# Attention block: per-half hand-offs for the weighted-value sum, the value projection and the output projection

A Trainium2 kernel in raw Bass, reviewed for correctness before it was run.

## The reference

~~~python
import numpy as np
import jax
import jax.numpy as jnp
def _softmax(x, axis=-1):
    return jax.nn.softmax(x, axis=axis)
def _gelu(x):
    return jax.nn.gelu(x, approximate=True)
def _silu(x):
    return jax.nn.silu(x)
def _sigmoid(x):
    return jax.nn.sigmoid(x)
def _layernorm(x, axis=-1, eps=1e-05):
    m = jnp.mean(x, axis=axis, keepdims=True)
    v = jnp.var(x, axis=axis, keepdims=True)
    return (x - m) / jnp.sqrt(v + eps)
def _scatter_add(tgt, idx, src, axis=0):
    return tgt.at[idx].add(src)
def _segment_sum(src, seg, n):
    return jax.ops.segment_sum(src, seg, n)
kernel_name = 'mk_seq_preln_d1_jaxref_r4_537309'
def setup_inputs(seed: int=0):
    np.random.seed(seed)
    _w = jnp.asarray
    def _L0_attn_setup():
        import jax, jax.numpy as jnp
        import numpy as np
        B, T, E, H = (2, 512, 256, 16)
        D = E // H
        key = jax.random.key(seed)
        k = jax.random.split(key, 6)
        return {'x': jax.random.normal(k[0], (B, T, E), dtype=jnp.float32), 'w_att_val': jax.random.normal(k[1], (H, D, D), dtype=jnp.float32) * (6.0 / D) ** 0.5, 'wv_w': jax.random.normal(k[2], (E, E), dtype=jnp.float32) * E ** (-0.5), 'wv_b': jnp.zeros((E,), dtype=jnp.float32), 'out_w': jax.random.normal(k[3], (E, E), dtype=jnp.float32) * E ** (-0.5), 'out_b': jnp.zeros((E,), dtype=jnp.float32)}
    _L0_attn_in = _L0_attn_setup()
    def _L0_ffn_setup():
        import jax, jax.numpy as jnp
        import numpy as np
        BLOCK = 16
        _GRID = jnp.array([0.0, 0.5, 1.0, 1.5, 2.0, 3.0, 4.0, 6.0], dtype=jnp.float32)
        _MID = jnp.array([0.25, 0.75, 1.25, 1.75, 2.5, 3.5, 5.0], dtype=jnp.float32)
        def fp4_quant_dequant(x):
            shape = x.shape
            xb = x.reshape(shape[:-1] + (shape[-1] // BLOCK, BLOCK))
            scale = jnp.max(jnp.abs(xb), axis=-1, keepdims=True) / 6.0
            scale = jnp.maximum(scale, jnp.float32(1e-12))
            xn = xb / scale
            idx = jnp.searchsorted(_MID, jnp.abs(xn))
            q = _GRID[idx] * jnp.sign(xn) * scale
            return q.reshape(shape)
        def fp4_linear(x, w):
            xq = fp4_quant_dequant(x)
            wq = fp4_quant_dequant(w)
            return jnp.einsum('bsk,nk->bsn', xq, wq)
        key = jax.random.key(seed)
        k1, k2, k3, k4 = jax.random.split(key, 4)
        H, I = (256, 704)
        x = jax.random.normal(k1, (4, 1024, H), dtype=jnp.float32)
        w_gate = jax.random.normal(k2, (I, H), dtype=jnp.float32) * 0.02
        w_up = jax.random.normal(k3, (I, H), dtype=jnp.float32) * 0.02
        w_down = jax.random.normal(k4, (H, I), dtype=jnp.float32) * 0.02
        return {'x': x, 'w_gate': w_gate, 'w_up': w_up, 'w_down': w_down}
    _L0_ffn_in = _L0_ffn_setup()
    _d = {'L0_attn_x': _L0_attn_in['x'], 'L0_attn_w_att_val': _L0_attn_in['w_att_val'], 'L0_attn_wv_w': _L0_attn_in['wv_w'], 'L0_attn_wv_b': _L0_attn_in['wv_b'], 'L0_attn_out_w': _L0_attn_in['out_w'], 'L0_attn_out_b': _L0_attn_in['out_b'], 'L0_ffn_w_gate': _L0_ffn_in['w_gate'], 'L0_ffn_w_up': _L0_ffn_in['w_up'], 'L0_ffn_w_down': _L0_ffn_in['w_down']}
    _x0 = _d['L0_attn_x']
    _d['L0_attn_x'] = jax.random.normal(jax.random.fold_in(jax.random.key(seed), 1), (16, 512, 256), dtype=_x0.dtype)
    del _x0
    return _d
def reference(L0_attn_x, L0_attn_w_att_val, L0_attn_wv_w, L0_attn_wv_b, L0_attn_out_w, L0_attn_out_b, L0_ffn_w_gate, L0_ffn_w_up, L0_ffn_w_down):
    def _L0_attn_ref(x, w_att_val, wv_w, wv_b, out_w, out_b):
        import jax, jax.numpy as jnp
        import numpy as np
        B, T, E, H = (2, 512, 256, 16)
        D = E // H
        b, t, e = x.shape
        h, d, _ = w_att_val.shape
        x_h = x.reshape(b, t, h, d).transpose(0, 2, 1, 3)
        xw = jnp.einsum('bhtd,hde->bhte', x_h, w_att_val)
        att = jnp.einsum('bhte,bhse->bhts', xw, x_h) / jnp.sqrt(jnp.asarray(d, x.dtype))
        att = jax.nn.softmax(att, axis=-1)
        vx = x @ wv_w.T + wv_b
        vx = vx.reshape(b, t, h, d).transpose(0, 2, 1, 3)
        o = jnp.einsum('bhts,bhsd->bhtd', att, vx)
        o = o.transpose(0, 2, 1, 3).reshape(b, t, e)
        return o @ out_w.T + out_b
    def _L0_ffn_ref(x, w_gate, w_up, w_down):
        import jax, jax.numpy as jnp
        import numpy as np
        BLOCK = 16
        _GRID = jnp.array([0.0, 0.5, 1.0, 1.5, 2.0, 3.0, 4.0, 6.0], dtype=jnp.float32)
        _MID = jnp.array([0.25, 0.75, 1.25, 1.75, 2.5, 3.5, 5.0], dtype=jnp.float32)
        def fp4_quant_dequant(x):
            shape = x.shape
            xb = x.reshape(shape[:-1] + (shape[-1] // BLOCK, BLOCK))
            scale = jnp.max(jnp.abs(xb), axis=-1, keepdims=True) / 6.0
            scale = jnp.maximum(scale, jnp.float32(1e-12))
            xn = xb / scale
            idx = jnp.searchsorted(_MID, jnp.abs(xn))
            q = _GRID[idx] * jnp.sign(xn) * scale
            return q.reshape(shape)
        def fp4_linear(x, w):
            xq = fp4_quant_dequant(x)
            wq = fp4_quant_dequant(w)
            return jnp.einsum('bsk,nk->bsn', xq, wq)
        gate = fp4_linear(x, w_gate)
        y = fp4_linear(x, w_up)
        h = jax.nn.silu(gate) * y
        return fp4_linear(h, w_down)
    x = L0_attn_x
    x = x + _L0_attn_ref(_layernorm(x, axis=-1), L0_attn_w_att_val, L0_attn_wv_w, L0_attn_wv_b, L0_attn_out_w, L0_attn_out_b)
    x = x + _L0_ffn_ref(_layernorm(x, axis=-1), L0_ffn_w_gate, L0_ffn_w_up, L0_ffn_w_down)
    return x
_drawn_inputs = setup_inputs
def setup_inputs(seed=0):
    import zlib
    import numpy as np
    out = dict(_drawn_inputs(seed))
    spreads = {'L0_attn_wv_b': (0.0, 0.1), 'L0_attn_out_b': (0.0, 0.1)}
    factors = {}
    for name, (base, spread) in spreads.items():
        noise = np.random.default_rng([zlib.crc32(name.encode()), seed]).standard_normal(out[name].shape)
        drawn = base * np.exp(spread * noise) if base else spread * noise
        out[name] = jnp.asarray(drawn.astype(out[name].dtype))
    for name, factor in factors.items():
        out[name] = (out[name] * factor).astype(out[name].dtype)
    return out
~~~

## The kernel before

This version passed the check below.

Parts that the change does not touch are left out, as marked.

~~~python
import concourse.bass as bass
from concourse import mybir
from contextlib import ExitStack
F32 = mybir.dt.float32
F32R = mybir.dt.float32r
ALU = mybir.AluOpType
ACT = mybir.ActivationFunctionType
AX = mybir.AxisListType
P = 128
B, T, E = 16, 512, 256
H, D = 16, 16
I = 704
TT = T // P
TILES = B * TT
HALVES = E // P
HH = H // HALVES
QUAD = 4
QUADS = H // QUAD
PAIRS = 2
ROWS = 2
BLK = 16
VW = 32
KM = 4 * D
STORES = (4 + 2) * 16
SLABS = 2 * I // P * HALVES + HALVES * ((I + P - 1) // P)
UNIT = 3
UNITS = B - 2
FK = [(k * P, min(P, I - k * P)) for k in range((I + P - 1) // P)]
CH = I // 2
SHIFT_MIN = 2.0 ** 22 + 2
TIE_DOWN = 1.0 - 2.0 ** -22
SCALE_MIN = 1e-12
EPS = 1e-5
# ... lines 34 to 37 left out
def normalized(dve, xn_row, x_row, mean, rstd):
    return dve.tensor_scalar(xn_row.rearrange("p (a d h) -> p a d h", d=D, h=HH),
                             x_row.rearrange("p o (a h d) -> p (o a) d h", d=D, h=HH),
                             mean, rstd, ALU.subtract, ALU.mult)
def wait(eng, semaphore, count):
    if not (isinstance(count, int) and count <= 0):
        eng.wait_ge(semaphore, count)
# ... lines 45 to 52 left out
def build(nc, x, w_att, wv_w, wv_b, out_w, out_b, w_gate, w_up, w_down, out):
    def dram(name, shape, dt):
        return nc.dram_tensor(name, shape, dt, kind="Internal").ap()
# ... lines 56 to 61 left out
    with whole:
        def sb(name, shape, dt=F32, ctx=whole):
            return ctx.enter_context(nc.sbuf_tensor(name, shape, dt))
# ... lines 65 to 76 left out
        sems = {n: whole.enter_context(nc.semaphore(n)) for n in
# ... lines 78 to 116 left out
def first_block(nc, ctx, x, w_att, wv_w, wv_b, out_w, out_b,
                xn, splits, v_dense, stats, mean_var, rstd, minus_half, eps, ident, x_all, out_T, out_bias,
                x_rows, q_rows, sems, qw_cols, vw_T, v_bias, q_stack, x_stack):
    def sb(name, shape, dt=F32):
        return ctx.enter_context(nc.sbuf_tensor(name, shape, dt))
    def pb(name, shape):
        return ctx.enter_context(nc.psum_tensor(name, shape, F32))
    def sem(name):
        return ctx.enter_context(nc.semaphore(name))
# ... lines 126 to 147 left out
    TURNS = [([vw_dh[:, n, a * P:(a + 1) * P] for a in range(HALVES) for n in range(HALVES)],
# ... lines 149 to 151 left out
    with nc.Block() as block:
        @block.sync
        def _(sp):
            def load_x(at, n, loaded):
                sp.dma_start(x_all[:, at * TT:(at + n) * TT, :],
                             x[at:at + n].rearrange("b (s p) e -> p (b s) e", p=P)).then_inc(loaded, 16)
            def store(a, dst, rows):
                for k, t in enumerate(rows):
# ... lines 160 to 162 left out
            sp.dma_start(vw[:, :, :], wv_w.rearrange("(n p) e -> p n e", p=P)).then_inc(vw_loaded, 16)
            sp.dma_start(v_bias[:, :], wv_b.partition_broadcast(P)).then_inc(bias_loaded, 16)
            load_x(1, 1, x_second)
            sp.dma_start(ow[:, :, :], out_w.rearrange("(n p) e -> p n e", p=P)).then_inc(ow_loaded, 16)
# ... lines 167 to 177 left out
        def _(pool):
# ... lines 179 to 190 left out
            for d in range(2):
                pool.wait_ge(mv_done, TT * (d + 1))
                wait(pool, xn_done, TT * d)
                pool.tensor_tensor(rstd[:, :], mean_var[:, :, 1], eps[:, :], ALU.add).then_inc(rstd_base, 1)
                pool.wait_ge(rstd_base, d + 1)
                pool.tensor_tensor(rstd[:, :], rstd[:, :], minus_half[:, :], ALU.pow).then_inc(rstd_done, 1)
        @block.scalar
        def _(act):
            def move(n):
# ... lines 200 to 205 left out
                elif dst.shape[1] != len(src):
                    bank = bank.rearrange("p (a n) t -> p a (n t)", a=dst.shape[1])
                act.activation(dst, bank, ACT.Copy).then_inc(moved, 1)
            act.wait_ge(qw_zero, 1)
            for k in range(HH):
# ... lines 211 to 249 left out
        def _(dve):
            def statistics(d):
                wait(dve, mv_done, TT * d)
                for s in range(TT):
                    dve.bn_stats(stats[:, s, :], x_all[:, d * TT + s:d * TT + s + 1, :]).then_inc(bn_done, 1)
            def aggregate(d):
                dve.wait_ge(bn_done, TT * (d + 1))
                wait(dve, xn_done, TT * d)
                for s in range(TT):
                    dve.bn_aggr(mean_var[:, s, :], stats[:, s, :]).then_inc(mv_done, 1)
# ... lines 260 to 293 left out
            for a in range(2):
                dve.wait_ge(v_made, a + 1)
                dve.tensor_tensor(v_dense[:, 2 * a:2 * a + 2, :], v_bank[a][:, :, :],
                                  v_bias[:, :].unsqueeze(1).broadcast_to([P, 2, E]), ALU.add).then_inc(v_done, 1)
def attention_block(nc, ctx, x, max_rows, w_gate, w_up, w_down, slabs, slabs_kept,
                    xn, splits, v_dense, stats, mean_var, rstd, minus_half, eps, ident,
                    x_all, out_T, out_bias, x_rows, q_rows, sems,
                    qw_cols, vw_T, v_bias, q_stack, x_stack):
    def sb(name, shape, dt=F32):
        return ctx.enter_context(nc.sbuf_tensor(name, shape, dt))
    def pb(name, shape):
        return ctx.enter_context(nc.psum_tensor(name, shape, F32))
    def sem(name):
        return ctx.enter_context(nc.semaphore(name))
# ... lines 308 to 314 left out
    probs = [sb(f"probs{j}", [P, QUAD, T]) for j in range(TT)]
    pv_rows = [sb(f"pv_rows{u}", [P, T]) for u in range(2)]
    pv_more = sb("pv_more", [P, T])
    o_rows = sb("o_rows", [P, TT, E])
    o_T = [sb(f"o_T{a}", [P, T]) for a in range(HALVES)]
# ... lines 320 to 325 left out
    tie_down = sb("tie_down", [P, 1])
    scores = [pb(f"scores{k}", [P, T]) for k in range(QUAD)]
    ring = [pb(f"ring{k}", [P, T]) for k in range(4)]
    stack_loaded = [sems[f"stack_loaded{g}"] for g in range(QUADS)]
    max_loaded = [sem(f"max_loaded{g}") for g in range(QUADS)]
    bn_done, mv_done, rstd_base, rstd_done, xn_done, xh_done, qh_done = (
        sems[n] for n in ("bn_done", "mv_done", "rstd_base", "rstd_done", "xn_done", "xh_done",
                          "qh_done"))
    stored = [sems[f"stored{a}"] for a in range(HALVES)]
    x_loaded, ffn_loaded = sem("x_loaded"), sem("ffn_loaded")
    STACK = ROWS * 3 * 16
    pool_set, v_spread = sem("pool_set"), sem("v_spread")
    x_low, q_low, x_centred = sem("x_low"), sem("q_low"), sem("x_centred")
    bias_added, max_stored = sem("bias_added"), sem("max_stored")
    m_ready, m_used, m_split, m_low, m_turned = (
        sem(n) for n in ("m_ready", "m_used", "m_split", "m_low", "m_turned"))
    s_ready, p_ready, pv_done, pv_begun, pv_ended, pv_summed = (
        sem(n) for n in ("s_ready", "p_ready", "pv_done", "pv_begun", "pv_ended", "pv_summed"))
    misc_ready, kept_used, sum_used, recip_done = (
        sem(n) for n in ("misc_ready", "kept_used", "sum_used", "recip_done"))
    w_copied, w_loaded, w_stored = sem("w_copied"), sem("w_loaded"), sem("w_stored")
    w_peak, w_scaled, w_inverted, w_tied, w_in_units, w_magnified, w_shifted, w_unshifted, w_quantized = (
        sem(n) for n in ("w_peak", "w_scaled", "w_inverted", "w_tied", "w_in_units", "w_magnified",
                         "w_shifted", "w_unshifted", "w_quantized"))
    LAST = B * QUADS - 1
    IN_STEP = {(0, 1): ("x0", "rows3"), (0, 3): ("q0", "x1", "turn0"), (1, 1): ("weights", "rows0"), (1, 3): ("v0", "turn1"),
               (2, 1): ("q1", "rows1"), (2, 3): ("proj0",), (3, 1): ("v1",), (3, 3): ("proj1", "rows2")}
    ALL = [kind for kinds in IN_STEP.values() for kind in kinds]
    PREPARE = ("x0", "q0", "x1", "q1", "v0", "v1")
    FINISH = ("rows3", "turn0", "turn1", "proj0", "proj1")
    BY_ACT = [kind for kind in ALL if kind[0] in "xqw" or kind[:4] == "turn"]
    BY_DVE = [kind for kind in ALL if kind not in BY_ACT]
    IDLE_AFTER = (0, 2)
    TILES_IN_RING = []
    for g in range(QUADS):
        for j in range(TT):
            TILES_IN_RING += [("max", g, QUAD * j + k) for k in range(QUAD)]
            if j % 2 == 0:
                TILES_IN_RING.append(("pv", g, j // 2))
                if (g, j) == IDLE_AFTER:
                    TILES_IN_RING.append(None)
            else:
                TILES_IN_RING += IN_STEP[g, j]
    assert len(TILES_IN_RING) % len(ring) == 0
    AT = {tile: n for n, tile in enumerate(TILES_IN_RING) if tile}
    def bank(tile):
        return ring[AT[tile] % len(ring)]
    def stands(kind, b):
        if not isinstance(b, int):
            return True
        if b < 0 or b > B:
            return False
        return {0: kind not in FINISH and kind != "weights", B - 1: kind not in PREPARE and kind != "weights",
                B: kind in FINISH}.get(b, True)
    def use(kind, b, kinds=ALL):
        order = [k for k in kinds if stands(k, b)]
        if isinstance(b, int):
            before = sum(stands(k, n) for n in range(b) for k in kinds)
        else:
            before = len(kinds) * b - sum(not stands(k, 0) for k in kinds)
        return before + order.index(kind)
    def uses_before(b, kinds):
        if isinstance(b, int):
            return sum(stands(k, n) for n in range(b) for k in kinds)
        return len(kinds) * b - sum(not stands(k, 0) for k in kinds)
# ... lines 391 to 408 left out
    def room(tiles, b):
        counts, sample = {}, {}
        for tile in tiles:
            n, c, probe = AT[tile], b, b if isinstance(b, int) else 2
            while True:
# ... lines 414 to 418 left out
                if in_ring(TILES_IN_RING[n], c):
                    semaphore, count = emptied(TILES_IN_RING[n], c)
                    size = emptied(TILES_IN_RING[n], probe)[1]
                    if semaphore not in counts or size > sample[semaphore]:
                        counts[semaphore], sample[semaphore] = count, size
                    break
# ... lines 425 to 429 left out
    STATS = {(0, 2): (0, 1), (0, 3): (2, 3)}
    AGGREGATE = (1, 2)
    WEIGHTS = {(1, 3): "peak", (2, 0): "scale", (2, 1): "invert", (3, 0): "shift", (3, 1): "unshift"}
    POOL_STEP = {(0, 0): ("maxima", "values0", "halves", "x0"), (0, 1): ("values1",), (0, 3): ("values2", "values3"),
# ... lines 434 to 436 left out
    ZEROED = 2
    POOL_SET = ZEROED + 3 + ROWS + 2 * QUADS
    COPIES = 12
    def head_of(place):
        return 2 * (place % ROWS) + place // ROWS
    with nc.Block() as block:
        @block.gpsimd
        def _(pool):
            def fill(n, at, value):
                wait(pool, pool_set, n)
                pool.memset(at, value).then_inc(pool_set, 1)
                return n + 1
            def set_up():
# ... lines 450 to 462 left out
            def deviation(d):
                pool.wait_ge(mv_done, TT * (d + 1))
                wait(pool, xn_done, TT * d)
                pool.tensor_tensor(rstd[:, :], mean_var[:, :, 1], eps[:, :], ALU.add).then_inc(rstd_base, 1)
                pool.wait_ge(rstd_base, d + 1)
                pool.tensor_tensor(rstd[:, :], rstd[:, :], minus_half[:, :], ALU.pow).then_inc(rstd_done, 1)
            def split_maxima(i, g, start):
# ... lines 470 to 473 left out
                pool.tensor_tensor(max_cols[u][:, 0:n].bitcast(F32R), neg_max[u][:, :],
                                   one[:, :].broadcast_to([P, n]), ALU.mult).then_inc(m_split, 1)
                pool.wait_ge(m_split, i + 1)
                pool.tensor_tensor(max_cols[u][:, n:2 * n].bitcast(F32R), neg_max[u][:, :],
                                   max_cols[u][:, 0:n], ALU.subtract).then_inc(m_low, 1)
            def ready_values(b, g, first):
                i = QUADS * b + g
                if not first:
                    pool.wait_ge(sum_used, uses_before(b, BY_DVE))
                pool.wait_ge(xn_done, TT * (b + 1))
                if not first:
                    pool.wait_ge(pv_done, 2 * (i - QUADS) + 2)
                at = x_all[:, bass.ds(i, 1), :].rearrange("p o e -> p (o e)")
                pool.tensor_tensor(at, at, out_bias[:, :], ALU.add).then_inc(bias_added, 1)
                pool.tensor_copy(v[g][:, :, :, 0:D], v_dense[:, :, g * QUAD * D:(g + 1) * QUAD * D]
                                 .rearrange("p s (h d) -> p s h d", d=D)).then_inc(v_spread, 1)
            def add_halves(i, g):
                pool.wait_ge(pv_begun, i + 1)
                pool.wait_ge(pv_ended, i + 1)
                pool.tensor_tensor(pv_rows[g % 2][:, :], pv_more[:, :], pv_rows[g % 2][:, :], ALU.add)\
                    .then_inc(pv_summed, 1)
            def split(kind, b):
                a = int(kind[1])
                at, high, low, high_done, low_done = (
                    (raw_x[a], xh, xl, xh_done, x_low) if kind[0] == "x" else
                    (raw_q, qh, ql, qh_done, q_low))
                pool.wait_ge(kept_used, use(kind, b, BY_ACT) + 1)
                pool.wait_ge(stored[a], STORES * (b + 1))
                pool.tensor_tensor(high[:, a, :], at[:, :], one[:, :].broadcast_to([P, T]), ALU.mult).then_inc(high_done, 1)
                pool.wait_ge(high_done, HALVES * (b + 1) + a + 1)
                pool.tensor_tensor(low[:, a, :], at[:, :], high[:, a, :].bitcast(F32), ALU.subtract)\
                    .then_inc(low_done, 1)
            def normalize(d, s):
                if s == 0:
                    pool.wait_ge(rstd_done, d + 1)
                    pool.wait_ge(misc_ready, use("x1", d - 2) + 1)
                else:
                    pool.wait_ge(xn_done, TT * d + s)
                pool.tensor_tensor(x_mid[:, :], x_all[:, bass.ds(d * TT + s, 1), :].rearrange("p o e -> p (o e)"),
                                   mean_var[:, s, 0:1].broadcast_to([P, E]), ALU.subtract).then_inc(x_centred, 1)
                pool.wait_ge(x_centred, TT * (d - 2) + s + 1)
                pool.tensor_tensor(xn[:, s, :].rearrange("p (a d h) -> p a d h", d=D, h=HH),
                                   x_mid[:, :].rearrange("p (a h d) -> p a d h", d=D, h=HH),
                                   rstd[:, s:s + 1].unsqueeze(2).unsqueeze(3).broadcast_to([P, HALVES, D, HH]),
                                   ALU.mult).then_inc(xn_done, 1)
            def weights(task, b):
                if task == "tie":
                    pool.wait_ge(w_peak, b + 1)
                    pool.tensor_tensor(w_raw[:, :], w_raw[:, :], tie_down[:, :].broadcast_to([P, UNIT * P]), ALU.mult).then_inc(w_tied, 1)
                elif task == "units":
                    pool.wait_ge(w_tied, b + 1)
# ... lines 525 to 567 left out
        def _(sp):
# ... lines 569 to 590 left out
            def load_weights(b):
                sp.dma_start(w_raw[:, :].rearrange("p (s c) -> p s c", c=P),
                             slabs[bass.ds(UNIT * b, UNIT)].rearrange("s p c -> p s c")).then_inc(w_loaded, 16)
            def store_weights(b):
                sp.wait_ge(kept_used, use("weights", b, BY_ACT) + 1)
                sp.dma_start(slabs_kept[bass.ds(UNIT * (b - 1), UNIT)].rearrange("s p c -> p s c"),
                             w_turned[:, :].rearrange("p (s c) -> p s c", c=P)).then_inc(w_stored, 16)
# ... lines 598 to 605 left out
            batch(B - 2)
            sp.wait_ge(sum_used, use("v1", B - 2, BY_DVE) + 1)
            gate_up_T, down_T = ffn_weights(xn, splits)
            sp.wait_ge(w_stored, 16 * (1 + UNITS))
# ... lines 610 to 621 left out
        def _(pe):
# ... lines 623 to 642 left out
            def weigh_values(b, g, second):
# ... lines 644 to 648 left out
                if not second:
                    pe.wait_ge(v_spread, i + 1)
                for j in steps:
                    pe.wait_ge(p_ready, QUAD * (TT * i + j + 1))
                    for k in range(QUAD):
                        h = head_of(k)
                        m = pe.matmul(bank(tile)[VW * h:VW * h + VW, :], v[q][:, j, h, :], probs[j][:, k, :],
                                      start=(j == steps[0]), stop=(j == steps[1]))
                m.then_inc(pv_done, 1)
            def prepare(kind, c):
                a, out = int(kind[1]), bank(kind)
                if kind[0] == "x":
                    pe.wait_ge(xn_done, TT * (c + 1))
                    for s in range(TT):
                        m = pe.transpose(out[:, s * P:(s + 1) * P], xn[:, s, a * P:(a + 1) * P], ident[:, :])
                elif kind[0] == "q":
                    pe.wait_ge(kept_used, use(f"x{a}", c - 1, BY_ACT) + 1)
                    m = pe.matmul(out[:, :], qw_cols[:, a, :], raw_x[a][:, :], start=True, stop=True)
                else:
                    pe.wait_ge(kept_used, use("x1", c - 1, BY_ACT) + 1)
                    for half in range(2):
                        s = 2 * a + half
                        for n in range(HALVES):
                            m = pe.matmul(out[:, half * E:(half + 1) * E], raw_x[n][:, s * P:(s + 1) * P],
                                          vw_T[:, n, :], start=(n == 0), stop=(n == HALVES - 1))
                m.then_inc(misc_ready, 1)
            def finish(kind, b):
                out, a = bank(kind), int(kind[4])
                if kind[:4] == "rows":
                    pe.wait_ge(pv_summed, QUADS * (b - (a == 3)) + a + 1)
                    for s in range(TT):
                        m = pe.transpose(out[:, s * P:(s + 1) * P], pv_rows[a % 2][:, s * P:(s + 1) * P],
                                         ident[:, :])
                elif kind[:4] == "turn":
                    if a == 0:
                        pe.wait_ge(sum_used, uses_before(b, BY_DVE))
                    else:
                        pe.wait_ge(sum_used, use("rows3", b, BY_DVE) + 1)
                    for s in range(TT):
                        m = pe.transpose(out[:, s * P:(s + 1) * P], o_rows[:, s, a * P:(a + 1) * P],
                                         ident[:, :])
                else:
                    pe.wait_ge(kept_used, use("turn1", b, BY_ACT) + 1)
                    for half in range(2):
                        t = 2 * a + half
                        for n in range(HALVES):
                            m = pe.matmul(out[:, half * E:(half + 1) * E], o_T[n][:, t * P:(t + 1) * P],
                                          out_T[:, n, :], start=(n == 0), stop=(n == HALVES - 1))
                m.then_inc(misc_ready, 1)
            def turn_weights(b):
                out = bank("weights")
                pe.wait_ge(w_quantized, b)
                for s in range(UNIT):
                    m = pe.transpose(out[:, s * P:(s + 1) * P], w_level[:, s * P:(s + 1) * P], ident[:, :])
                m.then_inc(misc_ready, 1)
            def other(kind, b):
                for semaphore, count in room([kind], b):
                    pe.wait_ge(semaphore, count)
                if kind == "weights":
                    turn_weights(b)
                elif kind in PREPARE:
                    prepare(kind, b + 1)
                else:
                    finish(kind, b)
            def quad(b, g, first, last):
                i = QUADS * b + g
                start = first and g == 0
# ... lines 716 to 732 left out
            def batch(b):
                for g in range(QUADS):
                    quad(b, g, isinstance(b, int) and b == 0, isinstance(b, int) and b == B - 1)
            for g in range(2):
                for n in range(PAIRS * TT):
# ... lines 738 to 740 left out
            with pe.Fori(1, B - 3) as b:
                batch(b)
            batch(B - 3)
            batch(B - 2)
            batch(B - 1)
            weigh_values(B, 0, True)
            for kind in [kind for kind in ALL if kind in FINISH]:
                other(kind, B)
        @block.scalar
        def _(act):
            def exponentials(i, j, start):
                for k in range(QUAD):
                    act.wait_ge(s_ready, QUAD * (TT * i + j) + k + 1)
                    if k == 0 and j % 2 == 0 and not start:
                        act.wait_ge(pv_done, 2 * (i - 1) + 1 + j // 2)
                    act.activation(probs[j][:, k, :], scores[k][:, :], ACT.Exp).then_inc(p_ready, 1)
            def end_half(i, g):
                act.wait_ge(pv_done, 2 * i + 2)
                wait(act, pv_summed, i)
                act.activation(pv_more[:, :], bank(("pv", (g + 1) % QUADS, 0))[:, :], ACT.Copy).then_inc(pv_ended, 1)
            def begin_half(i, g):
                act.wait_ge(pv_done, 2 * i + 1)
                act.activation(pv_rows[g % 2][:, :], bank(("pv", g, 1))[:, :], ACT.Copy).then_inc(pv_begun, 1)
            def turn(kind, b):
                act.wait_ge(misc_ready, use(kind, b) + 1)
                act.activation(o_T[int(kind[4])][:, :], bank(kind)[:, :], ACT.Copy).then_inc(kept_used, 1)
            def keep_weights(b):
                act.wait_ge(misc_ready, use("weights", b) + 1)
                act.wait_ge(w_stored, 16 * b)
                act.activation(w_turned[:, :], bank("weights")[:, 0:UNIT * P], ACT.Copy).then_inc(kept_used, 1)
            def weight_magnitude(b):
                act.wait_ge(w_in_units, b + 1)
                act.activation(w_level[:, :], w_units[:, :], ACT.Abs, scale=2.0 ** 22).then_inc(w_magnified, 1)
            def keep(kind, c):
                a = int(kind[1])
                act.wait_ge(misc_ready, use(kind, c - 1) + 1)
                if kind[0] == "x":
                    wait(act, x_low, HALVES * (c - 2) + a + 1)
                    act.activation(raw_x[a][:, :], bank(kind)[:, :], ACT.Copy).then_inc(kept_used, 1)
                else:
                    wait(act, q_low, HALVES * (c - 1) + a)
                    act.activation(raw_q[:, :], bank(kind)[:, :], ACT.Copy, scale=D ** -0.5).then_inc(kept_used, 1)
            def quad(b, g, first, last):
                i = QUADS * b + g
# ... lines 785 to 818 left out
            def load_x(c):
                act.dma_start(x_all[:, bass.ds(TT * c, TT), :],
                             x[bass.ds(c, 1)].rearrange("o (s p) e -> p (o s) e", p=P)).then_inc(x_loaded, 16)
            def batch(b):
                for g in range(QUADS):
                    quad(b, g, isinstance(b, int) and b == 0, isinstance(b, int) and b == B - 1)
            def copy_weights():
# ... lines 826 to 845 left out
                part = w_down[:, full * P:I].rearrange("(n p) c -> p n c", p=P)
                act.dma_start(last[:, :, 0:rest], part).then_inc(w_copied, 16)
                act.dma_start(last[:, :, rest:P], part[:, :, 0:P - rest]).then_inc(w_copied, 16)
                for a in range(HALVES):
                    n = (UNITS * UNIT - SLABS) // HALVES
# ... lines 851 to 866 left out
        def _(dve):
# ... lines 868 to 880 left out
            def statistics(d, tiles):
                wait(dve, mv_done, TT * d)
                dve.wait_ge(x_loaded, 16 * (d - 1))
                for s in tiles:
                    dve.bn_stats(stats[:, s, :], x_all[:, bass.ds(d * TT + s, 1), :]).then_inc(bn_done, 1)
            def aggregate_waits(d):
                dve.wait_ge(bn_done, TT * (d + 1))
                wait(dve, xn_done, TT * d)
            def aggregate():
                for s in range(TT):
                    dve.bn_aggr(mean_var[:, s, :], stats[:, s, :]).then_inc(mv_done, 1)
            def weights(task, b):
                if task == "peak":
                    dve.wait_ge(w_loaded, 16 * (b + 1))
                    dve.tensor_reduce(w_scale[:, :], blocks(w_raw[:, :]), AX.X, ALU.max, apply_absolute_value=True)\
                       .then_inc(w_peak, 1)
                elif task == "scale":
                    dve.wait_ge(w_peak, b + 1)
                    dve.tensor_scalar(w_scale[:, :], w_scale[:, :], 1.0 / 6.0, SCALE_MIN, ALU.mult, ALU.max)\
                       .then_inc(w_scaled, 1)
                elif task in ("shift", "unshift"):
                    before, after = (w_magnified, w_shifted) if task == "shift" else (w_shifted, w_unshifted)
                    dve.wait_ge(before, b + 1)
                    dve.scalar_tensor_tensor(out=w_units[:, :], in0=w_level[:, :], scalar=SHIFT_MIN, in1=w_units[:, :],
                                             op0=ALU.max, op1=ALU.subtract).then_inc(after, 1)
                else:
                    dve.wait_ge(w_scaled, b + 1)
                    dve.reciprocal(w_inverse[:, :], w_scale[:, :]).then_inc(w_inverted, 1)
            def keep_values(kind, c):
                a = int(kind[1])
                dve.wait_ge(misc_ready, use(kind, c - 1) + 1)
                wait(dve, v_spread, QUADS * c)
                dve.tensor_tensor(v_dense[:, 2 * a:2 * a + 2, :], bank(kind)[:, :].rearrange("p (s e) -> p s e", e=E),
                                  v_bias[:, :].unsqueeze(1).broadcast_to([P, 2, E]), ALU.add)\
                   .then_inc(sum_used, 1)
            def weigh_rows(kind, b):
                g = int(kind[4])
                rows = bank(kind)[:, :].rearrange("p (s h c) -> p s h c", h=QUAD, c=VW)
                dve.wait_ge(misc_ready, use(kind, b) + 1)
                dve.reciprocal(recip[g % 2][:, :, :], rows[:, :, :, D]).then_inc(recip_done, 1)
                dve.wait_ge(recip_done, QUADS * (b - (g == 3)) + g + 1)
                dst = o_rows[:, :, g * QUAD * D:(g + 1) * QUAD * D].rearrange("p s (h d) -> p s h d", d=D)
                dve.tensor_tensor(dst, rows[:, :, :, 0:D],
                                  recip[g % 2][:, :, :].unsqueeze(3).broadcast_to([P, TT, QUAD, D]),
                                  ALU.mult).then_inc(sum_used, 1)
            def add_residual(kind, b):
                dve.wait_ge(misc_ready, use(kind, b) + 1)
                dve.wait_ge(bias_added, TT * b)
                at = x_all[:, bass.ds(TT * (b - 1) + 2 * int(kind[4]), 2), :]
                dve.tensor_tensor(at, bank(kind)[:, :].rearrange("p (s e) -> p s e", e=E), at, ALU.add)\
                   .then_inc(sum_used, 1)
            def other(kind, b):
                if kind[0] == "v":
                    keep_values(kind, b + 1)
                elif kind[:4] == "rows":
                    weigh_rows(kind, b)
                elif kind[:4] == "proj":
                    add_residual(kind, b)
            def quad(b, g, first, last):
                i = QUADS * b + g
                ahead = not (last and g >= 2)
                turning = not (last and g == 3)
                norm = prepared(b + 2)
                for j in range(TT):
                    for s in range(TT):
                        if s == 2 and norm and (g, j) == AGGREGATE:
                            aggregate_waits(b + 2)
                        if ahead:
# ... lines 949 to 976 left out
def ffn_block(nc, ctx, x_all, ident, minus_half, eps, gate_up_T, down_T, out):
    def sb(name, shape, dt=F32):
        return ctx.enter_context(nc.sbuf_tensor(name, shape, dt))
    def pb(name, shape):
        return ctx.enter_context(nc.psum_tensor(name, shape, F32))
    def sem(name):
        return ctx.enter_context(nc.semaphore(name))
# ... lines 984 to 1004 left out
    MOVES = 2
    S = 6
    SLICES = [min(at, I - P) for at, _ in FK]
    SHARED = P - FK[-1][1]
    padded = sem("padded")
    ROUNDS = (-5, (1, TILES // 4 - 2), TILES + 2, 4)
    def exists(n):
        return not isinstance(n, int) or 0 <= n < TILES
    with nc.Block() as block:
        @block.gpsimd
        def _(pool):
            def deviation(n, u):
                pool.wait_ge(f_mv, n + 1)
                wait(pool, f_xn, n - 1)
                pool.tensor_tensor(rstd[u][:, :], mean_var[u][:, 1:2], eps[:, 0:1], ALU.add)\
                    .then_inc(f_base, 1)
# ... lines 1021 to 1023 left out
            def scale_back(n, level, scale, out, step, freed, freed_by, done):
                pool.wait_ge(step, S * (n + 1))
                wait(pool, freed, freed_by)
                pool.tensor_tensor(blocks(out), blocks(level), spread(scale, BLK), ALU.mult).then_inc(done, 1)
            def body(n, u):
# ... lines 1029 to 1039 left out
        def _(dve):
            def amax(n, src, scale, step, freed):
                wait(dve, freed, n - 1)
                dve.tensor_reduce(scale, blocks(src), AX.X, ALU.max, apply_absolute_value=True)\
                   .then_inc(step, 1)
# ... lines 1045 to 1063 left out
            def body(n, u):
# ... lines 1065 to 1068 left out
                for k in range(2):
                    if has_h:
                        dve.wait_ge(gu_made, 4 * n + 3 + k)
                        dve.wait_ge(gate_done, 2 * n + k + 1)
                        wait(dve, h_step, S * (n - 1) - 2)
                        dve.tensor_tensor(h[u][:, k * CH:(k + 1) * CH], gu_bank[2 + k][:, :],
                                          gate[u][:, k, :], ALU.mult).then_inc(h_made, 1)
# ... lines 1076 to 1093 left out
                if has_stats:
                    wait(dve, f_mv, n + 4)
                    dve.bn_stats(stats[w][:, :], x_all[:, bass.ds(n + 5, 1), :]).then_inc(f_bn, 1)
                if exists(n + 4):
                    dve.wait_ge(f_rstd, n + 5)
                    wait(dve, x_step, S * (n + 3) - 2)
                    dve.tensor_scalar(xn[u][:, :], x_all[:, bass.ds(n + 4, 1), :].rearrange("p o e -> p (o e)"),
                                      mean_var[u][:, 0:1], rstd[u][:, :], ALU.subtract, ALU.mult)\
                       .then_inc(f_xn, 1)
                if exists(n - 2):
                    dve.wait_ge(y_made, n - 1)
                    at = x_all[:, bass.ds(n - 2, 1), :].rearrange("p o e -> p (o e)")
                    dve.tensor_tensor(at, y_bank[:, :], at, ALU.add).then_inc(y_added, 1)
                if has_h:
                    shift(n, hs[3], hs[2], hs[4], h_step, h_mag_done)
# ... lines 1109 to 1122 left out
        def _(act):
# ... lines 1124 to 1126 left out
            def body(n, u):
# ... lines 1128 to 1133 left out
                for k in range(2):
                    if exists(n + 1):
                        act.wait_ge(gu_made, 4 * (n + 1) + k + 1)
                        if k == 0:
                            wait(act, h_made, 2 * n)
                        act.activation(gate[1 - u][:, k, :], gu_bank[k][:, :], ACT.Silu).then_inc(gate_done, 1)
                    if k == 0 and exists(n):
# ... lines 1141 to 1148 left out
        def _(pe):
            def turn_x(n, u):
                pe.wait_ge(x_quantized, n + 1)
                wait(pe, x_moved, n)
                for a in range(HALVES):
                    m = pe.transpose(x_bank[:, a, :], xq[u][:, a * P:(a + 1) * P], ident[:, :])
                m.then_inc(x_turned, 1)
            def gate_up(n, u):
                pe.wait_ge(x_moved, n + 1)
                for c in range(4):
                    if c < 2:
                        wait(pe, gate_done, 2 * (n - 1) + c + 1)
                    else:
                        wait(pe, h_made, 2 * (n - 1) + c - 1)
                    for a in range(HALVES):
                        m = pe.matmul(gu_bank[c][:, :], x_T[u][:, a, :], gate_up_T[:, a, c * CH:(c + 1) * CH],
                                      start=(a == 0), stop=(a == HALVES - 1))
                    m.then_inc(gu_made, 1)
            def turn_h(n, u):
                pe.wait_ge(h_quantized, n + 1)
                for k in range(2):
                    wait(pe, h_moved, MOVES * (n - 1) + (1 if k == 0 else MOVES))
                    for s, at in enumerate(SLICES[4 * k:4 * k + 4]):
                        m = pe.transpose(h_bank[k][:, s, :], hq[u][:, at:at + P], ident[:, :])
                    m.then_inc(h_turned, 1)
            def down(n, u):
                wait(pe, y_added, n)
                for k in range(len(SLICES)):
                    if k % 4 == 0:
# ... lines 1178 to 1193 left out
        def _(sp):
            rows = out.rearrange("b (s p) e -> p (b s) e", p=P)
            with sp.Fori(0, TILES) as n:
                sp.wait_ge(y_added, n + 1)
                sp.dma_start(rows[:, bass.ds(n, 1), :], x_all[:, bass.ds(n, 1), :]).then_inc(stored, 16)
            sp.wait_ge(stored, 16 * TILES)
_INS = ['L0_attn_x', 'L0_attn_w_att_val', 'L0_attn_wv_w', 'L0_attn_wv_b', 'L0_attn_out_w', 'L0_attn_out_b',
        'L0_ffn_w_gate', 'L0_ffn_w_up', 'L0_ffn_w_down']
_OUTS = [((16, 512, 256), 'float32')]
def kernel(**inputs):
# ... lines 1204 to 1209 left out
    for name in _INS:
        a = _np.ascontiguousarray(inputs[name])
        arrays[f"in_{name}_dram"] = a
        args.append(nc.dram_tensor(f"in_{name}_dram", a.shape, _mybir.dt.from_np(a.dtype), kind="ExternalInput").ap())
    for i, (shape, dtype) in enumerate(_OUTS):
        dt = _mybir.dt.from_np(_np.dtype(dtype))
        args.append(nc.dram_tensor(f"out_{i}_dram", shape, dt, kind="ExternalOutput").ap())
# ... lines 1217 to 1221 left out
~~~

## The change

The change shortens three producer-consumer waits in the attention block by passing data on in two halves instead of one whole tile. GpSimd adds the two partial weighted-value rows in two column halves, and the TensorE transposes start on the first half as soon as it is summed. For the value and output projections TensorE signals a new semaphore, `half_ready`, after the first 256 columns. VectorE can then add the bias or the residual to those columns while the second half is being multiplied.

~~~diff
--- before.py
+++ after.py
@@ -340,8 +340,9 @@
     m_ready, m_used, m_split, m_low, m_turned = (
         sem(n) for n in ("m_ready", "m_used", "m_split", "m_low", "m_turned"))
     s_ready, p_ready, pv_done, pv_begun, pv_ended, pv_summed = (
         sem(n) for n in ("s_ready", "p_ready", "pv_done", "pv_begun", "pv_ended", "pv_summed"))
+    half_ready = sem("half_ready")
     misc_ready, kept_used, sum_used, recip_done = (
         sem(n) for n in ("misc_ready", "kept_used", "sum_used", "recip_done"))
     w_copied, w_loaded, w_stored = sem("w_copied"), sem("w_loaded"), sem("w_stored")
     w_peak, w_scaled, w_inverted, w_tied, w_in_units, w_magnified, w_shifted, w_unshifted, w_quantized = (
@@ -354,8 +355,9 @@
     PREPARE = ("x0", "q0", "x1", "q1", "v0", "v1")
     FINISH = ("rows3", "turn0", "turn1", "proj0", "proj1")
     BY_ACT = [kind for kind in ALL if kind[0] in "xqw" or kind[:4] == "turn"]
     BY_DVE = [kind for kind in ALL if kind not in BY_ACT]
+    IN_HALVES = [kind for kind in ALL if kind[0] == "v" or kind[:4] == "proj"]
     IDLE_AFTER = (0, 2)
     TILES_IN_RING = []
     for g in range(QUADS):
         for j in range(TT):
@@ -489,10 +491,12 @@
                                  .rearrange("p s (h d) -> p s h d", d=D)).then_inc(v_spread, 1)
             def add_halves(i, g):
                 pool.wait_ge(pv_begun, i + 1)
                 pool.wait_ge(pv_ended, i + 1)
-                pool.tensor_tensor(pv_rows[g % 2][:, :], pv_more[:, :], pv_rows[g % 2][:, :], ALU.add)\
-                    .then_inc(pv_summed, 1)
+                for part in range(2):
+                    at = slice(part * T // 2, (part + 1) * T // 2)
+                    pool.tensor_tensor(pv_rows[g % 2][:, at], pv_more[:, at], pv_rows[g % 2][:, at], ALU.add)\
+                        .then_inc(pv_summed, 1)
             def split(kind, b):
                 a = int(kind[1])
                 at, high, low, high_done, low_done = (
                     (raw_x[a], xh, xl, xh_done, x_low) if kind[0] == "x" else
@@ -670,14 +674,17 @@
                         s = 2 * a + half
                         for n in range(HALVES):
                             m = pe.matmul(out[:, half * E:(half + 1) * E], raw_x[n][:, s * P:(s + 1) * P],
                                           vw_T[:, n, :], start=(n == 0), stop=(n == HALVES - 1))
+                        if half == 0:
+                            m.then_inc(half_ready, 1)
                 m.then_inc(misc_ready, 1)
             def finish(kind, b):
                 out, a = bank(kind), int(kind[4])
                 if kind[:4] == "rows":
-                    pe.wait_ge(pv_summed, QUADS * (b - (a == 3)) + a + 1)
                     for s in range(TT):
+                        if s % 2 == 0:
+                            pe.wait_ge(pv_summed, 2 * (QUADS * (b - (a == 3)) + a) + s // 2 + 1)
                         m = pe.transpose(out[:, s * P:(s + 1) * P], pv_rows[a % 2][:, s * P:(s + 1) * P],
                                          ident[:, :])
                 elif kind[:4] == "turn":
                     if a == 0:
@@ -693,8 +700,10 @@
                         t = 2 * a + half
                         for n in range(HALVES):
                             m = pe.matmul(out[:, half * E:(half + 1) * E], o_T[n][:, t * P:(t + 1) * P],
                                           out_T[:, n, :], start=(n == 0), stop=(n == HALVES - 1))
+                        if half == 0:
+                            m.then_inc(half_ready, 1)
                 m.then_inc(misc_ready, 1)
             def turn_weights(b):
                 out = bank("weights")
                 pe.wait_ge(w_quantized, b)
@@ -755,9 +764,9 @@
                         act.wait_ge(pv_done, 2 * (i - 1) + 1 + j // 2)
                     act.activation(probs[j][:, k, :], scores[k][:, :], ACT.Exp).then_inc(p_ready, 1)
             def end_half(i, g):
                 act.wait_ge(pv_done, 2 * i + 2)
-                wait(act, pv_summed, i)
+                wait(act, pv_summed, 2 * i)
                 act.activation(pv_more[:, :], bank(("pv", (g + 1) % QUADS, 0))[:, :], ACT.Copy).then_inc(pv_ended, 1)
             def begin_half(i, g):
                 act.wait_ge(pv_done, 2 * i + 1)
                 act.activation(pv_rows[g % 2][:, :], bank(("pv", g, 1))[:, :], ACT.Copy).then_inc(pv_begun, 1)
@@ -907,12 +916,13 @@
                     dve.wait_ge(w_scaled, b + 1)
                     dve.reciprocal(w_inverse[:, :], w_scale[:, :]).then_inc(w_inverted, 1)
             def keep_values(kind, c):
                 a = int(kind[1])
+                wait(dve, v_spread, QUADS * c)
+                dve.wait_ge(half_ready, use(kind, c - 1, IN_HALVES) + 1)
+                dve.tensor_tensor(v_dense[:, 2 * a, :], bank(kind)[:, 0:E], v_bias[:, :], ALU.add)
                 dve.wait_ge(misc_ready, use(kind, c - 1) + 1)
-                wait(dve, v_spread, QUADS * c)
-                dve.tensor_tensor(v_dense[:, 2 * a:2 * a + 2, :], bank(kind)[:, :].rearrange("p (s e) -> p s e", e=E),
-                                  v_bias[:, :].unsqueeze(1).broadcast_to([P, 2, E]), ALU.add)\
+                dve.tensor_tensor(v_dense[:, 2 * a + 1, :], bank(kind)[:, E:2 * E], v_bias[:, :], ALU.add)\
                    .then_inc(sum_used, 1)
             def weigh_rows(kind, b):
                 g = int(kind[4])
                 rows = bank(kind)[:, :].rearrange("p (s h c) -> p s h c", h=QUAD, c=VW)
@@ -923,12 +933,14 @@
                 dve.tensor_tensor(dst, rows[:, :, :, 0:D],
                                   recip[g % 2][:, :, :].unsqueeze(3).broadcast_to([P, TT, QUAD, D]),
                                   ALU.mult).then_inc(sum_used, 1)
             def add_residual(kind, b):
+                dve.wait_ge(bias_added, TT * b)
+                dve.wait_ge(half_ready, use(kind, b, IN_HALVES) + 1)
+                at = x_all[:, bass.ds(TT * (b - 1) + 2 * int(kind[4]), 2), :]
+                dve.tensor_tensor(at[:, 0, :], bank(kind)[:, 0:E], at[:, 0, :], ALU.add)
                 dve.wait_ge(misc_ready, use(kind, b) + 1)
-                dve.wait_ge(bias_added, TT * b)
-                at = x_all[:, bass.ds(TT * (b - 1) + 2 * int(kind[4]), 2), :]
-                dve.tensor_tensor(at, bank(kind)[:, :].rearrange("p (s e) -> p s e", e=E), at, ALU.add)\
+                dve.tensor_tensor(at[:, 1, :], bank(kind)[:, E:2 * E], at[:, 1, :], ALU.add)\
                    .then_inc(sum_used, 1)
             def other(kind, b):
                 if kind[0] == "v":
                     keep_values(kind, b + 1)
~~~

## The check

The check is the build for the chip, then a run in the instruction-level simulator with its race detector on. The run must end, and the outputs must be finite and agree with the reference within bounds. The ways it can end:

A. it passes
B. a data race: two accesses to the same memory (SBUF, PSUM or DRAM) that nothing orders, a PSUM bank conflict among them
C. a semaphore race: a wait that different increments can meet, or an increment or clear that is not ordered with a wait and can change what the wait sees
D. deadlock or hang: instructions wait on each other for ever, whether the build finds the cycle, the simulator stops, or the run times out
E. NaN or inf turns up in an output or on the way
F. wrong values: finite, but they differ from the reference by more than the check allows
G. a read of memory that was never written or still holds another tile's data, or an access out of bounds
H. the build refuses the kernel: no space, an operand or instruction that the hardware rules do not allow, or a check of the builder such as low-precision accumulation
I. the chip stops the program with an error

## The review, before the run

**`pv_summed`, now two increments per quad.** `add_halves` is the only visible producer.
- PE waits for `2 * (QUADS * (b - (a == 3)) + a) + s // 2 + 1`. With i the quad index, that is 2i+1 before s=0,1 (columns 0–255) and 2i+2 before s=2,3 (columns 256–511). These match the slices `0:256` and `256:512`.
- `end_half` must not overwrite `pv_more` before sum i-1 is complete, and `wait(act, pv_summed, 2 * i)` is exactly that count.
- PE reads columns 0–255 of `pv_rows` while GpSimd writes 256–511. This is SBUF with disjoint bytes, so it is safe.
- A stale wait on `pv_summed` in the omitted ACT or ring code would now pass early. Ring release for `pv` banks should hang on ACT's copies, so this is a small risk.

**`half_ready` counts.** `IN_HALVES` is [v0, proj0, v1, proj1].
- Batch 0 issues v0 and v1. Batches 1 to B-2 issue all four. Batches B-1 and B issue proj0 and proj1.
- For a symbolic b, `use` gives 4b-2 plus the index. At b=1 that is 2, which matches the two increments of batch 0.
- PE emits the kinds in `ALL` order, and only PE increments the semaphore. `keep_values` passes `c - 1`, which is PE's batch. No deadlock or semaphore race is visible.

**Wait order on DVE.** `v_spread` and `bias_added` are now waited for before the PE signals. All the same conditions were needed before, so no cycle is added.

**Completion of the first DVE add.** It carries no increment. The second add carries `sum_used`, on the same in-order queue. It releases both the bank and the result, and the two adds touch disjoint bytes.

**Shapes.** `v_dense[:, 2 * a, :]`, `bank(kind)[:, 0:E]` and `v_bias` are all [128, 256]. `at[:, 0, :]` slices the residual tile correctly. Each add has one PSUM operand. The arithmetic is unchanged, and nothing unwritten is read.

**PSUM banks: the place that deserves the least trust.** Each ring tile is `pb(f"ring{k}", [P, T])`: 512 fp32, or 2048 bytes per partition, which is one whole bank. The two projection halves are therefore columns 0–255 and 256–511 of the same bank, on all 128 partitions.
- After the half-0 matmuls PE does `m.then_inc(half_ready, 1)` and goes straight on to two more matmuls into `out[:, E:2E]`. It waits for nothing from DVE.
- DVE, released by `dve.wait_ge(half_ready, ...)`, runs `tensor_tensor(v_dense[:, 2 * a, :], bank(kind)[:, 0:E], ...)`. `add_residual` does the same with `at[:, 0, :]`.
- Nothing orders this read against the half-1 writes. `misc_ready` is waited for only afterwards, and `sum_used` guards only the next tenant of the bank.

The Trainium skill's page "PSUM — Partial Sum Buffer" says that a TensorE write and a VectorE read in one bank and 32-partition quadrant at the same time collide even at disjoint columns. Its rule is to guard by bank and quadrant, not by address. Disjoint columns are therefore no defence.

The previous version waited for `misc_ready`, after all four matmuls, before touching the bank. In the code shown, the other evacuations also wait for the matmuls or transposes that fill their bank. The exposure occurs four times per steady batch, starting with v0 in batch 0. The half-1 `start=True` clears bits rather than data, so values would survive if the detector looked only at bytes. That is the main way this could pass.

**Repair.** Place the two halves in different banks, or keep the read behind `misc_ready`.

Chances: A 0.17, B 0.74, C 0.02, D 0.02, E 0.01, F 0.01, G 0.01, H 0.01, I 0.01.

Forecast: B

## The result

The version failed with a data race.

~~~text
PsumBankConflict: PSUM bank conflict (core 0): DVE READ(ring0) and the earlier PE WRITE(ring0) both use PSUM bank 4, partitions 0-31, and nothing orders them: the earlier instruction is PE instruction #195 and engine DVE is only synchronized with PE instructions through #193. Two engines may not access one 2048-byte PSUM bank within the same 32-partition quadrant at the same time, reads included and whether or not their bytes overlap (here partitions 0-127 on PE and 0-127 on DVE): the bank is one single-ported RAM per partition and the hardware does not arbitrate. On trn2 the NEFF runs to completion and NRT reports TRAINIUM_NC_ERROR_TYPE_PSUM_COLLISION (NRT_EXEC_COMPLETED_WITH_ERR, code 1004), a colliding read can return corrupted data and a colliding Activation or DVE write is mostly dropped; measured for every pairing of a PE write, an Activation read or write and a DVE read or write in one block, clean across quadrants and across banks. Order the two with a semaphore wait, or put them on different banks. (neuron-cc's scheduler fences such pairs, in a pass concourse does not run; Tile serializes the accesses to each PSUM bank.)
Prior Instruction I-1488 :  PE Matmult out=[dt.float32@ring0_set+256:[[512, 128], [1, 256]]] in=[dt.float32@vw_T_set+256:[[512, 128], [1, 256]], dt.float32@raw_x1_set+128:[[512, 128], [1, 128]]] start_tensor_calc=False stop_tensor_calc=True tile_size=(128, 128) tile_position=(0, 0)  update:S[misc_ready]++1
Current Instruction I-5307 : DVE TensorTensor wait:S[half_ready]>=1 out=[dt.float32@v_dense_set:[[1024, 128], [1, 256]]] in=[dt.float32@ring0_set:[[512, 128], [1, 256]], dt.float32@v_bias_set:[[256, 128], [1, 256]]] op=AluOpType.add 
~~~

## The repair

A later version passed the same check. Against the failing version:

~~~diff
--- before.py
+++ after.py
@@ -335,34 +335,32 @@
     x_loaded, ffn_loaded = sem("x_loaded"), sem("ffn_loaded")
     STACK = ROWS * 3 * 16
     pool_set, v_spread = sem("pool_set"), sem("v_spread")
     x_low, q_low, x_centred = sem("x_low"), sem("q_low"), sem("x_centred")
     bias_added, max_stored = sem("bias_added"), sem("max_stored")
     m_ready, m_used, m_split, m_low, m_turned = (
         sem(n) for n in ("m_ready", "m_used", "m_split", "m_low", "m_turned"))
     s_ready, p_ready, pv_done, pv_begun, pv_ended, pv_summed = (
         sem(n) for n in ("s_ready", "p_ready", "pv_done", "pv_begun", "pv_ended", "pv_summed"))
-    half_ready = sem("half_ready")
     misc_ready, kept_used, sum_used, recip_done = (
         sem(n) for n in ("misc_ready", "kept_used", "sum_used", "recip_done"))
     w_copied, w_loaded, w_stored = sem("w_copied"), sem("w_loaded"), sem("w_stored")
     w_peak, w_scaled, w_inverted, w_tied, w_in_units, w_magnified, w_shifted, w_unshifted, w_quantized = (
         sem(n) for n in ("w_peak", "w_scaled", "w_inverted", "w_tied", "w_in_units", "w_magnified",
                          "w_shifted", "w_unshifted", "w_quantized"))
     LAST = B * QUADS - 1
     IN_STEP = {(0, 1): ("x0", "rows3"), (0, 3): ("q0", "x1", "turn0"), (1, 1): ("weights", "rows0"), (1, 3): ("v0", "turn1"),
                (2, 1): ("q1", "rows1"), (2, 3): ("proj0",), (3, 1): ("v1",), (3, 3): ("proj1", "rows2")}
     ALL = [kind for kinds in IN_STEP.values() for kind in kinds]
     PREPARE = ("x0", "q0", "x1", "q1", "v0", "v1")
     FINISH = ("rows3", "turn0", "turn1", "proj0", "proj1")
     BY_ACT = [kind for kind in ALL if kind[0] in "xqw" or kind[:4] == "turn"]
     BY_DVE = [kind for kind in ALL if kind not in BY_ACT]
-    IN_HALVES = [kind for kind in ALL if kind[0] == "v" or kind[:4] == "proj"]
     IDLE_AFTER = (0, 2)
     TILES_IN_RING = []
     for g in range(QUADS):
         for j in range(TT):
             TILES_IN_RING += [("max", g, QUAD * j + k) for k in range(QUAD)]
             if j % 2 == 0:
                 TILES_IN_RING.append(("pv", g, j // 2))
                 if (g, j) == IDLE_AFTER:
                     TILES_IN_RING.append(None)
@@ -669,20 +667,18 @@
                     pe.wait_ge(kept_used, use(f"x{a}", c - 1, BY_ACT) + 1)
                     m = pe.matmul(out[:, :], qw_cols[:, a, :], raw_x[a][:, :], start=True, stop=True)
                 else:
                     pe.wait_ge(kept_used, use("x1", c - 1, BY_ACT) + 1)
                     for half in range(2):
                         s = 2 * a + half
                         for n in range(HALVES):
                             m = pe.matmul(out[:, half * E:(half + 1) * E], raw_x[n][:, s * P:(s + 1) * P],
                                           vw_T[:, n, :], start=(n == 0), stop=(n == HALVES - 1))
-                        if half == 0:
-                            m.then_inc(half_ready, 1)
                 m.then_inc(misc_ready, 1)
             def finish(kind, b):
                 out, a = bank(kind), int(kind[4])
                 if kind[:4] == "rows":
                     for s in range(TT):
                         if s % 2 == 0:
                             pe.wait_ge(pv_summed, 2 * (QUADS * (b - (a == 3)) + a) + s // 2 + 1)
                         m = pe.transpose(out[:, s * P:(s + 1) * P], pv_rows[a % 2][:, s * P:(s + 1) * P],
                                          ident[:, :])
@@ -695,20 +691,18 @@
                         m = pe.transpose(out[:, s * P:(s + 1) * P], o_rows[:, s, a * P:(a + 1) * P],
                                          ident[:, :])
                 else:
                     pe.wait_ge(kept_used, use("turn1", b, BY_ACT) + 1)
                     for half in range(2):
                         t = 2 * a + half
                         for n in range(HALVES):
                             m = pe.matmul(out[:, half * E:(half + 1) * E], o_T[n][:, t * P:(t + 1) * P],
                                           out_T[:, n, :], start=(n == 0), stop=(n == HALVES - 1))
-                        if half == 0:
-                            m.then_inc(half_ready, 1)
                 m.then_inc(misc_ready, 1)
             def turn_weights(b):
                 out = bank("weights")
                 pe.wait_ge(w_quantized, b)
                 for s in range(UNIT):
                     m = pe.transpose(out[:, s * P:(s + 1) * P], w_level[:, s * P:(s + 1) * P], ident[:, :])
                 m.then_inc(misc_ready, 1)
             def other(kind, b):
                 for semaphore, count in room([kind], b):
@@ -911,41 +905,38 @@
                     before, after = (w_magnified, w_shifted) if task == "shift" else (w_shifted, w_unshifted)
                     dve.wait_ge(before, b + 1)
                     dve.scalar_tensor_tensor(out=w_units[:, :], in0=w_level[:, :], scalar=SHIFT_MIN, in1=w_units[:, :],
                                              op0=ALU.max, op1=ALU.subtract).then_inc(after, 1)
                 else:
                     dve.wait_ge(w_scaled, b + 1)
                     dve.reciprocal(w_inverse[:, :], w_scale[:, :]).then_inc(w_inverted, 1)
             def keep_values(kind, c):
                 a = int(kind[1])
+                dve.wait_ge(misc_ready, use(kind, c - 1) + 1)
                 wait(dve, v_spread, QUADS * c)
-                dve.wait_ge(half_ready, use(kind, c - 1, IN_HALVES) + 1)
-                dve.tensor_tensor(v_dense[:, 2 * a, :], bank(kind)[:, 0:E], v_bias[:, :], ALU.add)
-                dve.wait_ge(misc_ready, use(kind, c - 1) + 1)
-                dve.tensor_tensor(v_dense[:, 2 * a + 1, :], bank(kind)[:, E:2 * E], v_bias[:, :], ALU.add)\
+                dve.tensor_tensor(v_dense[:, 2 * a:2 * a + 2, :], bank(kind)[:, :].rearrange("p (s e) -> p s e", e=E),
+                                  v_bias[:, :].unsqueeze(1).broadcast_to([P, 2, E]), ALU.add)\
                    .then_inc(sum_used, 1)
             def weigh_rows(kind, b):
                 g = int(kind[4])
                 rows = bank(kind)[:, :].rearrange("p (s h c) -> p s h c", h=QUAD, c=VW)
                 dve.wait_ge(misc_ready, use(kind, b) + 1)
                 dve.reciprocal(recip[g % 2][:, :, :], rows[:, :, :, D]).then_inc(recip_done, 1)
                 dve.wait_ge(recip_done, QUADS * (b - (g == 3)) + g + 1)
                 dst = o_rows[:, :, g * QUAD * D:(g + 1) * QUAD * D].rearrange("p s (h d) -> p s h d", d=D)
                 dve.tensor_tensor(dst, rows[:, :, :, 0:D],
                                   recip[g % 2][:, :, :].unsqueeze(3).broadcast_to([P, TT, QUAD, D]),
                                   ALU.mult).then_inc(sum_used, 1)
             def add_residual(kind, b):
+                dve.wait_ge(misc_ready, use(kind, b) + 1)
                 dve.wait_ge(bias_added, TT * b)
-                dve.wait_ge(half_ready, use(kind, b, IN_HALVES) + 1)
                 at = x_all[:, bass.ds(TT * (b - 1) + 2 * int(kind[4]), 2), :]
-                dve.tensor_tensor(at[:, 0, :], bank(kind)[:, 0:E], at[:, 0, :], ALU.add)
-                dve.wait_ge(misc_ready, use(kind, b) + 1)
-                dve.tensor_tensor(at[:, 1, :], bank(kind)[:, E:2 * E], at[:, 1, :], ALU.add)\
+                dve.tensor_tensor(at, bank(kind)[:, :].rearrange("p (s e) -> p s e", e=E), at, ALU.add)\
                    .then_inc(sum_used, 1)
             def other(kind, b):
                 if kind[0] == "v":
                     keep_values(kind, b + 1)
                 elif kind[:4] == "rows":
                     weigh_rows(kind, b)
                 elif kind[:4] == "proj":
                     add_residual(kind, b)
             def quad(b, g, first, last):
~~~

## Which parts matter

Each of these was run through the same check:

- only the part of the repair at lines 678 to 679 (from `if half == 0:`) of the failing version: deadlocked ("DeadlockException: Deadlock detected! / simulate(): machine quiescent with 17 timeline(s) still parked — deadlock: /   core 0 I-1505: parked on SemWait { wait: SyncWait { sync_type: semaphore, id: 161, ant_name: Some("sum_used"), wait_mode: sem_ge_imm, wait_value: Some(2), wait_reg: None }, receive_overhead_ns: 12 }")
- only the part of the repair at lines 704 to 705 (from `if half == 0:`) of the failing version: failed with a data race, as before
- only the part of the repair at lines 920 to 924 (from `wait(dve, v_spread, QUADS * c)`) of the failing version: failed with a data race, as before
- only the part of the repair at lines 937 to 942 (from `dve.wait_ge(bias_added, TT * b)`) of the failing version: failed with a data race, as before
- the repair without its part at lines 344 to 344 (from `half_ready = sem("half_ready")`) of the failing version: passed the check
- the repair without its part at lines 359 to 359 (from `IN_HALVES = [kind for kind in ALL if kind[0] == "v" or kind[:4] == "pr`) of the failing version: passed the check

## Why

The fault is that VectorE reads a PSUM bank while TensorE may still be writing other columns of it. Each ring tile is `pb(f"ring{k}", [P, T])` with T = 512 in fp32. That is 2048 bytes per partition, one whole bank. Both halves of a projection go into that one tile, at columns 0–255 and 256–511.

In `prepare`, the second matmul of half 0 carries `m.then_inc(half_ready, 1)`, and PE runs the two half-1 matmuls with no wait in between. In `keep_values`, `dve.wait_ge(half_ready, use(kind, c - 1, IN_HALVES) + 1)` releases an add that reads `bank(kind)[:, 0:E]`. The wait on `misc_ready`, which of these four matmuls only the last raises, comes after that add.

The message fits the first such use, v0 of batch 0. `use("v0", 0, IN_HALVES) + 1` is 1, and the DVE instruction waits `S[half_ready]>=1`, reads `ring0_set` and writes the start of `v_dense_set`. The PE instruction writes `ring0_set+256` from `raw_x1_set+128` and `vw_T_set+256`, which is half 1, n = 1. It has `stop_tensor_calc=True` and updates `misc_ready`.

It is #195, and DVE is synchronized only through #193. If the four matmuls are numbered consecutively, #193 is the last of half 0, and #194 and #195 are half 1. The columns are disjoint, but the check goes by bank and quadrant. `add_residual` has the same shape with the proj tiles.

The cure is in the two VectorE parts. Both put `misc_ready` back before any read of the bank, so the read follows all four matmuls. This is real ordering and gives up the overlap inside the bank.

The runs of parts show that both are needed. With only `keep_values` repaired, a data race remains; the only early reader of a half left in the shown code is `add_residual`. With only `add_residual` repaired, a data race also remains, as `keep_values` still reads early.

Removing either pair of PE increments by itself cures nothing. Without the pair in `finish` a data race remains; the code for v0 is then unchanged.

Without the pair in `prepare`, the run deadlocks. In PE's order come the v0 matmuls of batch 0, later the waits for ring banks, and only in batch 1 proj0, because `stands` keeps the `FINISH` kinds out of batch 0. In DVE's order, `keep_values` for v0 waits for `half_ready` ≥ 1 before the add that raises `sum_used`. The `sum_used` uses of batch 0 run rows0, v0, rows1, v1, rows2, so the parked wait for 2 is a wait for v0's add. That add waits for a `half_ready` that would now come first from proj0 of batch 1. The message does not name the parked engine. PE waiting for v0's bank is the reading that fits, though some of the lines in `room` are left out.

The declaration `half_ready = sem("half_ready")` and the list `IN_HALVES` have nothing to do with it, since the repair passes with either left in. The halved `pv_summed` hand-off also stays in the passing version. The two VectorE parts without the removal of the PE increments should suffice, but that combination was not run.

The evidence does not settle whether the missing increment on the first of the two VectorE adds would have mattered. The repair removes that split, and no run isolates it. The tool text of the other racing runs is not printed.

## On a chip

It would do harm wherever the read and the half-1 matmuls overlap in time, and nothing in the code prevents that. The Trainium skill's page "PSUM — Partial Sum Buffer" reports that a TensorE write against a VectorE read in one bank and quadrant raises `PSUM_COLLISION` even at disjoint columns: the run ends with status 1004 and the colliding reads mostly return wrong data. No chip run of this kernel is shown.

## The review in hindsight

The forecast was right and named the cause. The deciding step was to compute the size of a ring tile, "512 fp32, or 2048 bytes per partition, which is one whole bank", and then to apply the bank-and-quadrant rule instead of looking at columns. It also saw that `misc_ready` comes too late and that `sum_used` guards only the next tenant. It placed the first exposure at v0 of batch 0, where the message's `S[half_ready]>=1` puts it.

Of the counts it cleared, the halved `pv_summed` waits survive in the passing version; the `half_ready` waits are gone from it, so their later counts stay unconfirmed. Its second repair, keeping the read behind `misc_ready`, is what the later version does. Its first, different banks for the two halves, was not run. Its clearing of the unsignalled first add was never tested, because the run stopped at the race.

## What to carry to other kernels

When a hand-off is split so that a consumer may start on part of a PSUM tile, work out which bank and which partitions each part occupies. Disjoint columns of one 2 KiB bank are not independent: a read must be ordered, before or after, with every access by another engine to that bank and quadrant that could overlap it. The same split of an SBUF tile, as with `pv_rows` here, passed the check. When undoing such a split, change the waits together with the increments: removing just the increments in `prepare` left this kernel deadlocked.
